# A change to a kernel

A Trainium2 kernel in raw Bass. Each change is traced through the code before it is run; then its result is given, and at the end why.

## The inputs

From the reference program:

~~~python
kernel_name = 'mk_conv_attn_hybrid_d2_conv_nhwc128_r2_56ab4b'
~~~

The reference program's inputs, by name, type and shape:

~~~text
x: float32 [2, 32, 32, 64]
L0_conv_w_qkv: float32 [64, 192]
L0_conv_b_qkv: float32 [192]
L0_conv_rpb: float32 [4, 13, 13]
L0_conv_w_proj: float32 [64, 64]
L0_conv_b_proj: float32 [64]
L1_attn_ln_weight: float32 [64]
L1_attn_ln_bias: float32 [64]
L1_ffn_ffn_w1: float32 [33, 19, 64, 256]
L1_ffn_ffn_b1: float32 [33, 19, 256]
L1_ffn_ffn_w2: float32 [33, 19, 256, 64]
L1_ffn_ffn_b2: float32 [33, 19, 64]
L1_ffn_wq: float32 [33, 19, 64, 64]
L1_ffn_wk: float32 [33, 19, 64, 64]
L1_ffn_wv: float32 [33, 19, 64, 64]
L1_ffn_wo: float32 [33, 19, 64, 64]
L1_ffn_attn_mask: bool [33, 19]
L1_ffn_ffn_mask: bool [33, 19]
~~~

## The kernel

This version passes the check below. Parts that the changes do not touch are left out, as marked.

~~~python
import concourse.bass as bass
from concourse import mybir
from concourse.alu_op_type import AluOpType as ALU
from contextlib import ExitStack
F32 = mybir.dt.float32
F32R = mybir.dt.float32r
I32 = mybir.dt.int32
U32 = mybir.dt.uint32
U8 = mybir.dt.uint8
ACT = mybir.ActivationFunctionType
AX = mybir.AxisListType
B, IMG, C = 2, 32, 64
N = IMG * IMG
NT = N // 128
NH, KW = 4, 7
HD = C // NH
RW = 2 * KW - 1
WIN = KW * IMG
OUTSIDE = 1.0e30
NB, NOPS = 33, 19
HID = 256
DEAD = 1000.0
OF_OP = 4096
WORD = 1 << 18
FIRST, REST = {}, {}
# ... lines 26 to 33 left out
REC = {"w1": (0, HID), "w2": (HID, HID + 2 * C), "b1": (HID + 2 * C, HID + 2 * C + 2), "b2": (HID + 2 * C + 2, HID + 2 * C + 3)}
NREC = HID + 2 * C + 3
PAD = IMG
def laid_out(i):
# ... lines 38 to 41 left out
    def put(name, v):
        to, cols = (first, FIRST) if name in FIRST else (rest, REST)
        lo, hi = cols[name]
        to[:v.shape[0], lo:hi] = v.reshape(v.shape[0], hi - lo)
    def diagonal(w):
        w = w.reshape(C, -1, C)
        out = np.zeros((B, C, w.shape[1], B, C), np.float32)
        for b in range(B):
            out[b, :, :, b, :] = w
        return out.reshape(B * C, -1)
# ... lines 52 to 63 left out
    put("qkb", np.tile(i["L0_conv_b_qkv"][:2 * C].reshape(2, C).T, (B, 1)))
    put("vb", i["L0_conv_b_qkv"][2 * C:].reshape(C, 1))
    for name, key in (("pb", "L0_conv_b_proj"), ("lnw", "L1_attn_ln_weight"), ("lnb", "L1_attn_ln_bias")):
# ... lines 67 to 74 left out
    return {
        "x_tok": np.ascontiguousarray(x.transpose(2, 1, 0, 3)),
        "x_chan": np.ascontiguousarray(i["x"].reshape(B, N, C).transpose(0, 2, 1).reshape(B * C, N)),
        "first": first, "rest": rest, "rec": rec,
        "rpb": np.pad(i["L0_conv_rpb"].reshape(NH, RW * RW)[:, ::-1], ((0, 0), (PAD, PAD))),
        "masks": np.stack([i["L1_ffn_attn_mask"].T.reshape(-1), i["L1_ffn_ffn_mask"].T.reshape(-1)])[None],
        "keys": (OF_OP * np.arange(NOPS, dtype=np.float32)[:, None] + 4 * np.arange(NB, dtype=np.float32)[None]).reshape(1, -1),
        "wq": i["L1_ffn_wq"], "wk": i["L1_ffn_wk"], "wv": i["L1_ffn_wv"], "wo": i["L1_ffn_wo"],
    }
def first_row(r):
    return min(max(r - KW // 2, 0), IMG - KW)
ROWS = 8
GROUPS = IMG // ROWS
LANES = ROWS * IMG
def slot(r, kr):
    return kr - r + (KW // 2 if r // ROWS < GROUPS - 1 else KW - 1)
SLOTS = max(slot(r, first_row(r) + KW - 1) for r in range(IMG)) + 1
def key_rows(g, part):
    for kr in range(IMG):
        qs = [q for q in range(ROWS * g + part.start, ROWS * g + part.stop) if first_row(q) <= kr < first_row(q) + KW]
        if qs:
            yield kr, qs[0], len(qs)
def build(nc, x_tok, x_chan, first, rest, rec, rpb, masks, keys, wq, wk, wv, wo, out):
    ctx = ExitStack()
    with ctx:
        def sb(name, shape, dt=F32):
            return ctx.enter_context(nc.sbuf_tensor(name, shape, dt))
        def sem(name):
            return ctx.enter_context(nc.semaphore(name))
        sfirst = sb("sfirst", [128, FIRST["all"][1]])
        srest = sb("srest", [128, REST["all"][1]])
        def kc(name, rows=128):
            t, cols = (sfirst, FIRST) if name in FIRST else (srest, REST)
            lo, hi = cols[name]
            return t[0:rows, lo:hi]
        ident = kc("ident")
# ... lines 111 to 115 left out
        bias = sb("bias", [128, RW, IMG])
# ... lines 117 to 126 left out
        sneg = sb("sneg", [128, 4, WIN])
# ... lines 128 to 132 left out
        dinv = sb("dinv", [128, 2, B, ROWS, IMG])
# ... lines 134 to 151 left out
        stage = sb("stage", [128, NREC - HID])
        w1 = sb("w1", [128, HID])
        live = sb("live", [128, NREC - HID])
        w2l = live[:, 0:2 * C].rearrange("p (k d) -> p k d", k=2)
        b1l = live[:, 2 * C:2 * C + 2]
        b2l = live[:, 2 * C + 2:2 * C + 3]
        aw = sb("aw", [128, 4, B, C])
        m8 = sb("m8", [1, 2, NB * NOPS], U8)
        z0 = sb("z0", [128, 2])
        mx8 = sb("mx8", [1, 8])
        base = sb("base", [1, NOPS * NB])
        past = sb("past", [1, NB])
        chosen = sb("chosen", [1, NOPS])
        best = sb("best", [1, NOPS])
        word = sb("word", [1, 1])
        step_i = sb("step_i", [1, 1], I32)
        step_f = sb("step_f", [1, 1])
        ctl = sb("ctl", [1, 1], I32)
        sims = [big, sim1]
        spare = probT[:, :, :, :, :].rearrange("p g r b w -> p (g r b w)")
# ... lines 172 to 176 left out
        xn = kT[:, :].rearrange("p (t b c) -> p t b c", **tokens)
        flatp = prob[:, :, :].rearrange("p i w -> p (i w)")
        t2 = flatp[:, 0:N].rearrange("p (t b c) -> p t b c", **tokens)
        mf = flatp[0:1, N:N + 2 * NB * NOPS].rearrange("u (i n) -> u i n", i=2)
        xchan = flatp[:, 0:N]
        rawbias = sim1[:, 0:RW * IMG].rearrange("p (d k) -> p d k", d=RW)
        code = dinv[0:1, :, :, :, :].rearrange("u g b r w -> u (g b r w)")[:, 0:NOPS * NB]
        ahead = sneg[0:1, :, :].rearrange("u i w -> u (i w)")[:, 0:NOPS * NB]
        t1b = cen[:, :, :, :]
        y = vbd[:, NT:2 * NT, :, :]
        xc = vbd[:, 2 * NT:3 * NT, :, :].rearrange("p t b c -> p b t c")
        H = att[:, :]
# ... lines 189 to 193 left out
        PS = ctx.enter_context(nc.psum_tensor("PS", [128, 8 * 512], F32))
        def bank(i, n=1):
            return PS[:, 512 * i:512 * (i + n)]
        token0, row0 = bank(7)[:, 0:2], bank(7)[0:1, C:2 * C]
        d_x = [sem("d_x0"), sem("d_x1")]
        d_first, d_rest, d_xtok, d_rpb = sem("d_first"), sem("d_rest"), sem("d_xtok"), sem("d_rpb")
        d_mask, d_w1, d_wr, d_aw, d_out = sem("d_mask"), sem("d_w1"), sem("d_wr"), sem("d_aw"), sem("d_out")
# ... lines 201 to 204 left out
        pe_hT, pe_row, pe_h, pe_oT = sem("pe_hT"), sem("pe_row"), sem("pe_h"), sem("pe_oT")
# ... lines 206 to 216 left out
        decided, rest_live = sem("decided"), sem("rest_live")
# ... lines 218 to 229 left out
        NQ = 2
        HALF = N // NQ
        def pending(eng, reg):
            return eng.snap(eng.snap(reg, min_val=0, max_val=WORD - 1) % OF_OP, min_val=0, max_val=OF_OP - 1)
        def hold(eng, s, value):
            eng.wait_ge(s, value)
            eng.sem_inc(held, 1)
        block = ctx.enter_context(nc.Block())
        @block.sync
        def _(sp):
            for j in range(NQ):
                sp.dma_start(xchan[:, HALF * j:HALF * j + HALF], x_chan[:, HALF * j:HALF * j + HALF]).then_inc(d_x[j], 16)
            sp.dma_start(sfirst[:, :], first).then_inc(d_first, 16)
            for h in range(NH):
                src = bass.AP(rpb.tensor, rpb.offset + h * (RW * RW + 2 * PAD) + PAD + (KW - 1) - (IMG - 1),
                              [[1, IMG], [RW, RW], [1, IMG]])
                sp.dma_start(rawbias[IMG * h:IMG * h + IMG, :, :], src).then_inc(d_rpb, 16)
            sp.dma_start(srest[:, :], rest).then_inc(d_rest, 16)
            sp.dma_start(xtok[:, :, :, :], x_tok).then_inc(d_xtok, 16)
            sp.dma_start(m8[:, :, :], masks).then_inc(d_mask, 16)
            sp.dma_start(base[:, :], keys).then_inc(d_mask, 16)
            n = sp.alloc_register("sp_n")
            nf = sp.alloc_register("sp_nf")
            na = sp.alloc_register("sp_na")
            for r in (n, nf, na):
                sp.reg_mov(r, 0)
            key = sp.alloc_register("sp_key")
            sp.wait_ge(decided, 1)
            sp.reg_load(key, ctl[0:1, 0:1])
            with sp.While(lambda: sp.snap(key) % OF_OP < 4 * NB):
                k = pending(sp, key)
                op = sp.snap(sp.snap(key) // OF_OP, min_val=0, max_val=NOPS - 1)
                row = sp.snap((k // 4) * NOPS + op, min_val=0, max_val=NB * NOPS - 1)
                with sp.If((k // 2) % 2 == 1):
                    done = sp.snap(nf)
                    sp.wait_ge(pe_zb[1], done * 4 + 1)
                    sp.dma_start(w1[:, :], rec[bass.ds(row, 1), :, 0:HID].rearrange("u p w -> (u p) w")).then_inc(d_w1, 16)
                    sp.wait_ge(rest_live, done + 1)
                    sp.dma_start(stage[:, :], rec[bass.ds(row, 1), :, HID:NREC].rearrange("u p w -> (u p) w")).then_inc(d_wr, 16)
                    sp.reg_add(nf, nf, 1)
                with sp.If(k % 2 == 1):
                    sp.wait_ge(pe_ay, sp.snap(na) * NQ + 1)
                    for i in range(4):
                        for b in range(B):
                            sp.dma_start(aw[C * b:C * b + C, i, b, :],
                                         aw_v[i][bass.ds(row, 1), :, :].rearrange("u c d -> (u c) d")).then_inc(d_aw, 16)
                    sp.reg_add(na, na, 1)
                sp.reg_add(n, n, 1)
# ... lines 278 to 284 left out
        def _(pool):
            made = [0]
            def then(ins):
                made[0] += 1
                ins.then_inc(pool_links, 1)
                pool.wait_ge(pool_links, made[0])
# ... lines 291 to 302 left out
            nc.gpsimd.tensor_tensor(xtok[:, :, :, :].rearrange("p t b c -> p (t b) c"),
                                    xtok[:, :, :, :].rearrange("p t b c -> p (t b) c"),
                                    brow[:, :].unsqueeze(1).broadcast_to([128, NT * B, C]), ALU.add).then_inc(pool_xb, 1)
            def diagonals(g):
                pool.wait_ge(dve_ri, g + 1)
                if g >= 2:
                    pool.wait_ge(pe_rb, g - 1)
                for b in range(B):
                    ins = nc.gpsimd.tensor_tensor(
                        dinv[:, g % 2, b, :, :],
                        kc("eye32").unsqueeze(1).broadcast_to([128, ROWS, IMG]),
                        prinv[:, ROWS * g:ROWS * g + ROWS, b].unsqueeze(2).broadcast_to([128, ROWS, IMG]), ALU.mult)
                ins.then_inc(pool_d, 1)
            def norm1(g):
# ... lines 317 to 328 left out
                if not last:
                    twice = [128, 4, 2, C]
                    nc.gpsimd.tensor_tensor(xn2[:, 2 * g:2 * g + 2, :, :].rearrange("p t b (k c) -> p (t b) k c", k=2),
                                            cen[:, 2 * g:2 * g + 2, :, :].rearrange(flat).unsqueeze(2).broadcast_to(twice),
                                            rs[:, 3, cols].unsqueeze(2).unsqueeze(3).broadcast_to(twice), ALU.mult).then_inc(pool_xn, 1)
                nc.gpsimd.tensor_tensor(a[:, 2 * g:2 * g + 2, :, :].rearrange(flat), cen[:, 2 * g:2 * g + 2, :, :].rearrange(flat),
                                        rs[:, 2, cols].unsqueeze(2).broadcast_to(wide), ALU.mult).then_inc(pool_a, 1)
# ... lines 336 to 346 left out
            def half(j):
                return slice(4 * j, 4 * j + 4), slice(4 * B * j, 4 * B * j + 4 * B, B)
            def inverse_root(n, cols):
                pool.wait_ge(dve_ve0, n)
                then(nc.gpsimd.tensor_tensor(rstd[:, cols], sd[:, 0, cols], minus_half[:, 0:1].broadcast_to([128, NT // 2]), ALU.pow))
# ... lines 352 to 364 left out
        def _(pe):
            pe.sem_inc(pe_ay, 1)
            pe.sem_inc(pe_zb[1], 1)
            def keep_clock(n, to=bank(5), of=srest[:, 0:512]):
                for _ in range(n):
                    nc.tensor.matmul(to[:, 0:of.shape[1]], of[:, 0:128], of, start=True, stop=True)
# ... lines 371 to 384 left out
            def values(r):
                for h in range(NH):
                    ins = nc.tensor.matmul(bank(0, 2)[IMG * h:IMG * h + IMG, IMG * r:IMG * r + IMG],
                                           gnT[:, IMG * r:IMG * r + IMG],
                                           wqkv[:, 2, :].rearrange("p (b c) -> p b c", b=B)[:, :, HD * h:HD * h + HD],
                                           start=True, stop=True)
                if r % 16 == 15:
                    ins.then_inc(pe_v, 1)
            RING = (2, 3, 7)
            def scores(r):
                if r >= len(RING):
                    pe.wait_ge(dve_s, B * (r - len(RING) + 1))
                elif r == 2:
                    pe.wait_ge(act_k, 2)
                for b in range(B):
                    ins = nc.tensor.matmul(bank(RING[r % 3])[:, 256 * b:256 * b + WIN],
                                           qbd[:, r, b, :, :].rearrange("p h w -> p (h w)"),
                                           kT[:, IMG * first_row(r):IMG * first_row(r) + WIN],
                                           start=True, stop=True)
                ins.then_inc(pe_s, 1)
# ... lines 405 to 432 left out
            def project(g):
                pe.wait_ge(dve_att, g + 1)
                if g < GROUPS - 1:
                    pe.wait_ge(act_rb, g + 1)
                else:
                    pe.wait_ge(dve_t1, g)
                for t in (2 * g, 2 * g + 1):
                    ins = nc.tensor.matmul(bank(6)[:, LANES + 128 * (t % 2):LANES + 128 * (t % 2) + 128],
                                           att[:, 128 * t:128 * t + 128], wpr, start=True, stop=True)
                ins.then_inc(pe_pr, 1)
            def normal_tokens(j):
                if j == 0:
                    pe.wait_ge(pool_xn, 2)
                else:
                    pe.wait_ge(pool_xn, 3)
                    pe.wait_ge(dve_xn, 1)
                for b in range(B):
                    for t in range(4 * j, 4 * j + 4):
                        to = bank(b) if j == 0 else bank(7 - b)
                        ins = nc.tensor.transpose(to[:, 128 * (t % 4):128 * (t % 4) + 128], xn2[:, t, b, :], ident)
                    ins.then_inc(pe_nT, 1)
# ... lines 454 to 514 left out
            def similarities(b, m):
                i = NT * b + m
                if m == 0:
                    pe.wait_ge(dve_xa, NQ * (b + 1))
                    pe.wait_ge(act_xa, B + b + 1)
                if i >= 2:
                    pe.wait_ge(act_e, i - 1)
                for part, lhs in enumerate((xh, xl)):
                    for j in range(NQ):
                        ins = nc.tensor.matmul(bank(2 + 2 * (i % 2) + j), lhs[:, b, 128 * m:128 * m + 128],
                                               xa[:, b, HALF * j:HALF * j + HALF], start=part == 0, stop=part == 1)
                ins.then_inc(pe_sim, 1)
            def row_norms(b, j):
                pe.wait_ge(dve_rinv, NQ * b + j + 1)
                if b == 1:
                    pe.wait_ge(act_e, B * NT)
                for t in range(4 * j, 4 * j + 4):
                    ins = nc.tensor.matmul(bank(2 * b + j)[:, 128 * (t % 4):128 * (t % 4) + 128],
                                           rinv[:, NT * b + t:NT * b + t + 1].broadcast_to([128, 128]), ident, start=True, stop=True)
                ins.then_inc(pe_rB, 1)
# ... lines 535 to 548 left out
            def to_tokens(b, j, to):
                pe.wait_ge(act_us, NQ * b + j + 1)
                for t in range(4 * j, 4 * j + 4):
                    ins = nc.tensor.matmul(to[:, C * t:C * t + C], us[:, b, 128 * t:128 * t + 128], kc("fold"),
                                           start=True, stop=True)
                ins.then_inc(pe_y, 1)
# ... lines 555 to 600 left out
                    keep_clock(1)
                else:
                    keep_clock(1)
            with pe.While(lambda: pe.snap(key) % OF_OP < 4 * NB):
                k = pending(pe, key)
                with pe.If(k % 2 == 1):
                    done, have = pe.snap(na), pe.snap(hv)
# ... lines 608 to 643 left out
                    for j in range(NQ):
                        nc.tensor.matmul(bank(6 - j), aw[:, 3, :, :].rearrange("p b c -> p (b c)"),
                                         ao[:, HALF * j:HALF * j + HALF], start=True, stop=True).then_inc(pe_ay, 1)
                    pe.reg_add(na, na, 1)
                    pe.reg_add(hv, hv, 1)
                with pe.If((k // 2) % 2 == 0):
                    hold(pe, h_half[0], pe.snap(hv))
                    nc.tensor.transpose(bank(1)[0:1, 0:C], H[0:C, 0:1], ident[0:C, 0:C]).then_inc(pe_row, 1)
                with pe.If((k // 2) % 2 == 1):
                    done = pe.snap(nf)
                    have = pe.snap(hv)
                    def hidden(j, mc):
                        for b in range(B):
                            nc.tensor.matmul(bank(4 * j + 2 * mc + b), w1[C * b:C * b + C, 128 * mc:128 * mc + 128],
                                             H[C * b:C * b + C, HALF * j:HALF * j + HALF],
                                             start=True, stop=True).then_inc(pe_zb[b], 1)
                    def new_state(j, mc):
                        for b in range(B):
                            ins = nc.tensor.matmul(bank(4 * j)[C * b:C * b + C, :], w2l[:, mc, :], z[:, j, b, mc, :],
                                                   start=mc == 0, stop=mc == 1)
                        if mc == 1:
                            ins.then_inc(pe_h, 1)
# ... lines 666 to 669 left out
                                               start=True, stop=True)
                    ins.then_inc(pe_z0, 1)
                    hidden(0, 0)
                    hold(pe, rest_live, done + 2)
                    pe.wait_ge(act_z0, done + 1)
                    for kc_ in range(2):
                        nc.tensor.matmul(row0, z0[:, kc_:kc_ + 1], w2l[:, kc_, :], start=kc_ == 0, stop=False)
                    nc.tensor.matmul(row0, b2l[:, :], ident[:, 0:C], start=False, stop=True).then_inc(pe_row, 1)
                    hidden(0, 1)
                    hold(pe, h_half[1], have)
                    hidden(1, 0)
                    hold(pe, decided, pe.snap(n) + 2)
                    hidden(1, 1)
                    for j in range(NQ):
                        for mc in range(2):
                            pe.wait_ge(act_z, done * 5 + 2 * j + mc + 1 + (j == 1 and mc == 1))
                            if (j, mc) != (1, 1):
                                pe.wait_ge(dve_z, done * 3 + 2 * j + mc + 1)
                            new_state(j, mc)
                    pe.reg_add(nf, nf, 1)
# ... lines 690 to 701 left out
        def _(act):
            act.sem_inc(act_ap, 1)
            act.wait_ge(d_first, 16)
            def have_table(n, f):
                nc.scalar.activation(warm[:, n:n + 1], kc("pairavg")[:, 0:1], f)
            have_table(0, ACT.Sqrt)
# ... lines 708 to 711 left out
            def queries(j, h):
                rows = slice(IMG // 2 * j, IMG // 2 * (j + 1))
                ins = nc.scalar.activation(qbd[0:C, rows, 0, h, :], bank(4 + j)[0:C, :].rearrange("p (r w) -> p r w", w=IMG),
                                           ACT.Identity, scale=kc("qmask", C)[:, h:h + 1], bias=qbm[0:C, h:h + 1])
                if h == NH - 1:
                    ins.then_inc(act_q, 1)
            def values(c, h):
                if h == 0:
                    act.wait_ge(pe_v, c + 1)
                if (c, h) == (0, 0):
                    act.wait_ge(zeroed, 2)
                part = slice(IMG * h, IMG * h + IMG)
                ins = nc.scalar.activation(vbd[part, 16 * c:16 * c + 16, :, HD * h:HD * h + HD],
                                           bank(c)[part, :].rearrange("p (r b d) -> p r b d", b=B, d=HD), ACT.Copy)
                if h == NH - 1:
                    ins.then_inc(act_v, 1)
            def divisors(g):
                act.wait_ge(pe_rb, g + 1)
                if g >= 2:
                    act.wait_ge(dve_att, g - 1)
                nc.scalar.activation(rbs[:, g % 2, :], bank(7 if g == GROUPS - 1 else 6)[:, 0:LANES], ACT.Copy).then_inc(act_rb, 1)
            def high(n):
                act.wait_ge(pe_nT, n + 1)
                j, b = n // B, n % B
                of, cols = bank(b) if j == 0 else bank(7 - b), slice(HALF * j, HALF * j + HALF)
                nc.scalar.activation(xh[:, b, cols], of, ACT.Copy).then_inc(act_xh, 1)
                act.wait_ge(act_xh, n + 1)
                nc.scalar.activation(xa[0:C, b, cols], xh[0:C, b, cols].bitcast(F32), ACT.Copy).then_inc(act_xa, 1)
# ... lines 740 to 742 left out
            for j in range(NQ):
                act.wait_ge(pe_k, j + 1)
                nc.scalar.activation(kT[:, HALF * j:HALF * j + HALF], bank(6 + j), ACT.Identity,
                                     bias=qkb[:, 1:2]).then_inc(act_k, 1)
            for i in range(B * IMG):
                if i < 8 and i % 2 == 0:
# ... lines 749 to 754 left out
                nc.scalar.activation(prob[:, i // 4 % 3, WIN * (i % 4):WIN * (i % 4) + WIN], sneg[:, i % 4, :], ACT.Exp,
                                     scale=-1.0, bias=nmax[:, i:i + 1], accum_out=psumr[:, i:i + 1]).then_inc(act_p, 1)
                if i in range(8, 16) and i % 2:
                    values(0, (i - 8) // 2)
# ... lines 759 to 772 left out
            def expsim(b, m):
                i = NT * b + m
                act.wait_ge(pe_sim, i + 1)
                nc.scalar.activation(sims[b][:, N * m:N * m + N], bank(2 + 2 * (i % 2), 2), ACT.Exp, scale=2.0,
                                     accum_out=rsum[:, i:i + 1]).then_inc(act_e, 1)
            def expcol(b, m):
                i = NT * b + m
                act.wait_ge(dve_r, i + 1)
                if b == 0:
                    if m >= 4:
                        act.wait_ge(pe_u, m - 3)
                    to, of = ff[:, m % 4, :], rr[:, m % 4, :]
                else:
                    to, of = big[:, N * m:N * m + N], sim1[:, N * m:N * m + N]
                nc.scalar.activation(to, of, ACT.Exp, accum_out=csum[:, i:i + 1]).then_inc(act_f, 1)
            def take_sums(b, j):
                act.wait_ge(pe_u, NT if b == 0 else NT + j + 1)
                nc.scalar.activation(us[:, b, HALF * j:HALF * j + HALF], bank(6 - 2 * b + j), ACT.Copy).then_inc(act_us, 1)
            def root(n, j):
                act.wait_ge(dve_ve1, n + 1)
                cols = slice(4 * B * j + 1, 4 * B * j + 4 * B, B)
                nc.scalar.activation(sd[:, 1, cols], sd[:, 0, cols], ACT.Sqrt).then_inc(act_sqrt, 1)
# ... lines 795 to 819 left out
            act.wait_ge(decided, 1)
            act.reg_load(key, ctl[0:1, 0:1])
            root(3, 1)
            with act.While(lambda: act.snap(key) % OF_OP < 4 * NB):
                k = pending(act, key)
                with act.If(k % 2 == 1):
                    with act.Fori(0, NT):
# ... lines 827 to 832 left out
                    act.nop()
                with act.If((k // 2) % 2 == 1):
                    done = act.snap(nf)
                    have_table(4, ACT.Relu)
                    hold(act, rest_live, done + 2)
                    act.wait_ge(pe_z0, done + 1)
                    for mc in range(2):
                        ins = nc.scalar.activation(z0[:, mc:mc + 1], token0[:, mc:mc + 1], ACT.Relu, bias=b1l[:, mc:mc + 1])
                    ins.then_inc(act_z0, 1)
                    for i, (j, b, mc) in enumerate(((0, 0, 0), (0, 0, 1), (1, 0, 0), (1, 0, 1), (1, 1, 1))):
                        act.wait_ge(pe_zb[b], done * 4 + (i + 1 if b == 0 else 5))
                        nc.scalar.activation(z[:, j, b, mc, :], bank(4 * j + 2 * mc + b), ACT.Relu,
                                             bias=b1l[:, mc:mc + 1]).then_inc(act_z, 1)
                    act.wait_ge(pe_h, done * NQ + 2)
                    nc.scalar.activation(H[:, HALF:2 * HALF], bank(4), ACT.Identity, bias=b2l[:, 0:1]).then_inc(h_half[1], 1)
                    act.reg_add(nf, nf, 1)
                act.reg_add(n, n, 1)
# ... lines 850 to 852 left out
        def _(dve):
            links = [0]
            def link(ins):
                links[0] += 1
                ins.then_inc(chain, 1)
                dve.wait_ge(chain, links[0])
# ... lines 859 to 870 left out
            dve.wait_ge(dve_avg, 1)
            v.tensor_tensor(gtmp[:, 1:2], gtmp[:, 1:2], gmv[:, 1:2], ALU.add).then_inc(dve_avg, 1)
            dve.wait_ge(d_first, 16)
            v.tensor_scalar(qbm[:, :], kc("qmask"), qkb[:, 0:1], None, ALU.mult).then_inc(dve_qb, 1)
            dve.wait_ge(pe_avg, 2)
            v.tensor_scalar(gtmp[:, 2:3], bank(2)[:, 1:2], 1e-5, None, ALU.add).then_inc(dve_var, 1)
            dve.wait_ge(act_sd, 1)
            link(v.reciprocal(gtmp[:, 4:5], gtmp[:, 3:4]))
            for j in range(NQ):
                v.tensor_scalar(gnT[:, HALF * j:HALF * j + HALF], xchan[:, HALF * j:HALF * j + HALF], bank(2)[:, 0:1],
                                gtmp[:, 4:5], ALU.subtract, ALU.mult).then_inc(dve_gn, 1)
            dve.wait_ge(d_rpb, 16 * NH)
            backwards = bass.AP(rawbias.tensor, rawbias.offset + RW * IMG - 1, [rawbias.ap[0], [-IMG, RW], [-1, IMG]])
# ... lines 884 to 886 left out
            def queries(j, h):
                rows = slice(IMG // 2 * j, IMG // 2 * (j + 1))
                if h == 0:
                    dve.wait_ge(pe_q, j + 1)
                ins = v.tensor_scalar(qbd[C:2 * C, rows, 1, h, :],
                                      bank(4 + j)[C:2 * C, :].rearrange("p (r w) -> p r w", w=IMG),
                                      qkb[C:2 * C, 0:1], kc("qmask")[C:2 * C, NH + h:NH + h + 1], ALU.add, ALU.mult)
                if h == NH - 1:
                    ins.then_inc(dve_q, 1)
# ... lines 896 to 898 left out
            dve.wait_ge(pe_vb, 1)
            v.tensor_tensor(brow[:, :], kc("pb"), bank(1)[:, 0:C], ALU.add).then_inc(dve_brow, 1)
            def shifted_scores(i):
                r = i // B
                d = first_row(r) - r + KW - 1
                dve.wait_ge(pe_s, r + 1)
                if i >= 4:
                    dve.wait_ge(act_p, i - 3)
                v.tensor_tensor_reduce(out=sneg[:, i % 4, :],
                                       in0=bank((2, 3, 7)[r % 3])[:, 256 * (i % B):256 * (i % B) + WIN],
                                       in1=bias[:, d:d + KW, :].rearrange("p d k -> p (d k)"), scale=1.0, scalar=3.0e38,
                                       op0=ALU.add, op1=ALU.min, accum_out=nmax[:, i:i + 1]).then_inc(dve_s, 1)
            def flip(c):
                g = c // 4
# ... lines 913 to 928 left out
            def normalise(g):
                dve.wait_ge(pe_pv, g + 1)
                dve.wait_ge(act_rb, g + 1)
                v.tensor_tensor(att[:, LANES * g:LANES * g + LANES], bank(4 + g % 2)[:, 0:LANES], rbs[:, g % 2, :],
                                ALU.mult).then_inc(dve_att, 1)
            def residual(g):
                dve.wait_ge(pe_pr, g + 1)
                dve.wait_ge(pool_xb, 1)
                v.tensor_tensor(t1[:, 2 * g:2 * g + 2, :, :].rearrange("p t b c -> p (t b c)"),
                                bank(6)[:, LANES:LANES + 2 * 128],
                                xtok[:, 2 * g:2 * g + 2, :, :].rearrange("p t b c -> p (t b c)"), ALU.add).then_inc(dve_t1, 1)
            def token_stats(src, cols):
                for t, b in cols:
                    ins = v.bn_stats(bst[:, B * t + b, :], src[:, t, b, :])
                link(ins)
                for t, b in cols:
                    ins = v.bn_aggr(mv[:, B * t + b, :], bst[:, B * t + b, :])
                link(ins)
            EPS = 1e-5
            def norm1_stats(g):
                dve.wait_ge(dve_t1, g + 1)
                token_stats(t1, [(t, b) for t in (2 * g, 2 * g + 1) for b in range(B)])
                cols = slice(4 * g, 4 * g + 4)
                v.tensor_scalar(rs[:, 0, cols], mv[:, cols, 1], EPS, None, ALU.add)
                v.tensor_scalar(rs[:, 1, cols], mv[:, cols, 1], float(C), EPS * 1e-24, ALU.mult, ALU.max)
                dve.drain()
                dve.sem_inc(dve_rs, 1)
            def low(n):
                j, b = n // B, n % B
                dve.wait_ge(act_xh, n + 1)
                src, cols = bank(b) if j == 0 else bank(7 - b), slice(HALF * j, HALF * j + HALF)
                link(v.tensor_tensor(xl[:, b, cols], src, xh[:, b, cols].bitcast(F32), ALU.subtract))
                v.tensor_copy(xa[C:2 * C, b, cols], xl[C:2 * C, b, cols].bitcast(F32)).then_inc(dve_xa, 1)
            def diagonals(g):
                dve.wait_ge(dve_ri, g + 1)
                dve.wait_ge(pe_rb, g - 1)
                for b in range(B):
                    ins = v.tensor_tensor(dinv[:, g % 2, b, :, :], kc("eye32").unsqueeze(1).broadcast_to([128, ROWS, IMG]),
                                          prinv[:, ROWS * g:ROWS * g + ROWS, b].unsqueeze(2).broadcast_to([128, ROWS, IMG]), ALU.mult)
                ins.then_inc(dve_d, 1)
# ... lines 969 to 1000 left out
            for b in range(B):
                for j in range(NQ):
                    low(B * j + b)
            dve.wait_ge(d_mask, 32)
            link(v.tensor_copy(mf[:, :, :], m8[:, :, :]))
            link(v.scalar_tensor_tensor(mf[0:1, 0, :], mf[0:1, 1, :], 2.0, mf[0:1, 0, :], ALU.mult, ALU.add))
            link(v.tensor_scalar(mf[0:1, 1, :], mf[0:1, 0, :], 0.0, DEAD, ALU.is_equal, ALU.mult))
            link(v.tensor_tensor(mf[0:1, 0, :], mf[0:1, 0, :], mf[0:1, 1, :], ALU.add))
            link(v.tensor_tensor(code[:, :], mf[0:1, 0, :], base[:, :], ALU.add))
            def best_of(keys_):
                link(v.tensor_reduce(best[:, :], keys_.rearrange("u (o s) -> u o s", s=NB), AX.X, ALU.min))
                link(v.tensor_scalar(best[:, :], best[:, :], 1.0 / WORD, None, ALU.mult))
            best_of(code[:, :])
            def inverse_sums(b, j):
                dve.wait_ge(act_e, NT * b + 4 * j + 4)
                at = slice(NT * b + 4 * j, NT * b + 4 * j + 4)
                v.reciprocal(rinv[:, at], rsum[:, at]).then_inc(dve_rinv, 1)
            def rows(b, m):
                if b == 0 and m >= 4:
                    dve.wait_ge(pe_u, m - 3)
                of = sims[b][:, N * m:N * m + N]
                v.tensor_tensor(rr[:, m % 4, :] if b == 0 else of, of, bank(2 * b, 2), ALU.mult).then_inc(dve_r, 1)
            def columns(b, m):
                i = NT * b + m
                dve.wait_ge(act_f, i + 1)
                link(v.reciprocal(cinv[:, i:i + 1], csum[:, i:i + 1]))
                v.tensor_scalar(xc[:, b, m, :], a[:, m, b, :], cinv[:, i:i + 1], None, ALU.mult).then_inc(dve_xc, 1)
            for j in range(NQ):
                inverse_sums(0, j)
# ... lines 1030 to 1039 left out
            def keep(b, tiles, of):
                n = len(tiles)
                t = slice(tiles[0], tiles[0] + n)
                link(v.scalar_tensor_tensor(y[:, t, b, :], of[:, C * t.start:C * t.stop].rearrange("p (t c) -> p t c", c=C), -0.1,
                                            a[:, t, b, :], ALU.mult, ALU.add))
            def variances(src, b, tiles, eps, signal):
                token_stats(src, [(t, b) for t in tiles])
                cols = slice(B * tiles[0] + b, B * tiles[-1] + b + 1, B)
                v.tensor_scalar(sd[:, 0, cols], mv[:, cols, 1], eps, None, ALU.add).then_inc(signal, 1)
            def half(j):
                return range(4 * j, 4 * j + 4)
# ... lines 1051 to 1065 left out
            def normed(j, of, n):
                tiles = half(j)
                cols = slice(4 * B * j + 1, 4 * B * j + 4 * B, B)
                dve.wait_ge(pe_y, NQ + j + 1)
                keep(1, tiles, of)
                variances(y, 1, tiles, 1e-6, dve_ve1)
                for t in tiles:
                    ins = v.scalar_tensor_tensor(y[:, t, 1, :], y[:, t, 1, :], mv[:, B * t + 1, 0:1], kc("lnw"), ALU.subtract, ALU.mult)
                dve.wait_ge(act_sqrt, n)
                link(v.reciprocal(rstd[:, cols], sd[:, 1, cols]))
                for t in tiles:
                    ins = v.scalar_tensor_tensor(t2[:, t, 1, :], y[:, t, 1, :], rstd[:, B * t + 1:B * t + 2], t1b[:, t, 1, :],
                                                 ALU.mult, ALU.add)
                link(ins)
                variances(t2, 1, tiles, 1e-5, dve_ve1)
                at = slice(4 * j, 4 * j + 4)
                v.tensor_tensor(y[:, at, 1, :], t2[:, at, 1, :], mv[:, cols, 0].unsqueeze(2).broadcast_to([128, 4, C]), ALU.subtract)
                dve.wait_ge(act_sqrt, n + 1)
                link(v.reciprocal(rstd[:, cols], sd[:, 1, cols]))
                ins = v.tensor_tensor(xn[:, at, 1, :], y[:, at, 1, :], rstd[:, cols].unsqueeze(2).broadcast_to([128, 4, C]), ALU.mult)
                ins.then_inc(dve_h0, 1)
            def decide(row):
                dve.drain()
                v.max(mx8[:, :], row)
                dve.drain()
                v.scalar_tensor_tensor(chosen[:, :], row, mx8[0:1, 0:1], best[:, :], ALU.is_lt, ALU.max)
                dve.drain()
                v.tensor_reduce(word[:, :], chosen[:, :], AX.X, ALU.min)
                dve.drain()
                v.tensor_scalar(ctl[:, :], word[:, :], float(WORD), None, ALU.mult).then_inc(decided, 1)
            def past_steps():
                dve.drain()
                v.tensor_scalar(step_i[:, :], ctl[:, :], OF_OP - 1, None, ALU.bitwise_and)
                dve.drain()
                v.tensor_copy(step_f[:, :], step_i[:, :])
                dve.drain()
                v.tensor_scalar(past[:, :], base[:, 0:NB], step_f[0:1, 0:1], DEAD, ALU.is_le, ALU.mult)
                dve.drain()
                v.tensor_tensor(ahead[:, :].rearrange("u (o s) -> u o s", s=NB), code[:, :].rearrange("u (o s) -> u o s", s=NB),
                                past[:, :].unsqueeze(1).broadcast_to([1, NOPS, NB]), ALU.add)
            def steps_ahead():
                dve.drain()
                v.tensor_reduce(best[:, :], ahead[:, :].rearrange("u (o s) -> u o s", s=NB), AX.X, ALU.min)
                dve.drain()
                v.tensor_scalar(best[:, :], best[:, :], 1.0 / WORD, None, ALU.mult)
            dve.wait_ge(pool_h0, 1)
            decide(xn[0:1, 0, 0, 0:NOPS])
            dve.wait_ge(pool_t1b, 1)
            normed(0, bank(1), 1)
            dve.wait_ge(pool_t2, 2)
            variances(t2, 0, half(1), 1e-5, dve_ve0)
            normed(1, bank(6), 3)
            past_steps()
            steps_ahead()
            n, nf, na, nt, hv = (dve.alloc_register(f"dve_{s}") for s in ("n", "nf", "na", "nt", "hv"))
            for r in (n, nf, na, nt):
                dve.reg_mov(r, 0)
            dve.reg_mov(hv, 1)
            key = dve.alloc_register("dve_key")
            dve.reg_load(key, ctl[0:1, 0:1])
            dve.wait_ge(pe_hT, 2)
            v.tensor_copy(H[:, HALF:2 * HALF], bank(6)).then_inc(h_half[1], 1)
            with dve.While(lambda: dve.snap(key) % OF_OP < 4 * NB):
                k = pending(dve, key)
                with dve.If(k % 2 == 1):
                    done = dve.snap(na)
# ... lines 1132 to 1136 left out
                    with dve.Fori(0, NT) as t:
                        tiles = dve.snap(nt)
                        v.tensor_copy(aqs, aq[:, bass.ds(t * 128, 128)]).then_inc(dve_aqs, 1)
                        for b in range(B):
                            hold(dve, pe_asc, tiles * B + b + 1)
                            v.tensor_reduce(am_stat[:, 0:1], bank(0, 2), AX.X, ALU.max, negate=True)
                            dve.drain()
                            v.tensor_scalar(am_stat[:, 1:2], am_stat[:, 0:1], C ** -0.5, None, ALU.mult).then_inc(dve_amx, 1)
                            hold(dve, act_ap, tiles * B + b + 2)
                            v.reciprocal(am_stat[:, 3:4], am_stat[:, 2:3])
                            dve.drain()
                            v.tensor_scalar(ap_, ap_, am_stat[:, 3:4], None, ALU.mult).then_inc(dve_apn, 1)
                            hold(dve, pe_atr, tiles * B + b + 1)
                            v.tensor_copy(apt, bank(2, 2)).then_inc(dve_apt, 1)
# ... lines 1151 to 1158 left out
                with dve.If((k // 2) % 2 == 0):
                    hold(dve, pe_row, dve.snap(n) + 1)
                    decide(bank(1)[0:1, 0:NOPS])
                    past_steps()
                    steps_ahead()
                with dve.If((k // 2) % 2 == 1):
                    done = dve.snap(nf)
                    hold(dve, d_wr, done * 16 + 16)
                    hold(dve, h_half[1], dve.snap(hv))
                    v.tensor_copy(live[:, :], stage[:, :]).then_inc(rest_live, 1)
                    dve.drain()
                    hold(dve, pe_row, dve.snap(n) + 1)
                    decide(row0[:, 0:NOPS])
                    for i, (j, mc) in enumerate(((0, 0), (0, 1), (1, 0))):
                        dve.wait_ge(pe_zb[1], done * 4 + i + 2)
                        v.tensor_scalar(z[:, j, 1, mc, :], bank(4 * j + 2 * mc + 1), b1l[:, mc:mc + 1], 0.0,
                                        ALU.add, ALU.max).then_inc(dve_z, 1)
                    past_steps()
                    dve.wait_ge(pe_h, done * NQ + 1)
                    v.tensor_scalar(H[:, 0:HALF], bank(0), b2l[:, 0:1], None, ALU.add).then_inc(h_half[0], 1)
                    steps_ahead()
                    dve.reg_add(nf, nf, 1)
# ... lines 1181 to 1183 left out
            for j in range(NQ):
                dve.wait_ge(pe_oT, j + 1)
                v.tensor_tensor(cen[:, 4 * j:4 * j + 4, :, :].rearrange("p t b c -> p (t b c)"), bank(2 + j),
                                t2[:, 4 * j:4 * j + 4, :, :].rearrange("p t b c -> p (t b c)"), ALU.add).then_inc(dve_o, 1)
def kernel(**inputs):
    import numpy as _np
# ... lines 1190 to 1194 left out
    for name, v in laid_out({k: _np.asarray(v) for k, v in inputs.items()}).items():
        v = _np.ascontiguousarray(v)
        arrays[f"in_{name}_dram"] = v
        args.append(nc.dram_tensor(f"in_{name}_dram", v.shape, _mybir.dt.from_np(v.dtype), kind="ExternalInput").ap())
    args.append(nc.dram_tensor("out_dram", (128, NT, B, C), F32, kind="ExternalOutput").ap())
# ... lines 1200 to 1203 left out
~~~

## The check

Each version is built for the chip and then run in the instruction-level simulator with its race detector on. The run must end, and the outputs must be finite and agree with the reference within bounds. A version can fail by a data race, a semaphore race, a deadlock, NaN or inf, wrong values, a read of memory that it has not written, or a refusal by the build. The simulator fills memory that was never written with NaN and refuses most reads of bytes that still belong to an earlier tile.

## Change 1, to the kernel above

~~~diff
--- before.py
+++ after.py
@@ -77,8 +77,9 @@
         "x_chan": np.ascontiguousarray(i["x"].reshape(B, N, C).transpose(0, 2, 1).reshape(B * C, N)),
         "first": first, "rest": rest, "rec": rec,
         "rpb": np.pad(i["L0_conv_rpb"].reshape(NH, RW * RW)[:, ::-1], ((0, 0), (PAD, PAD))),
-        "masks": np.stack([i["L1_ffn_attn_mask"].T.reshape(-1), i["L1_ffn_ffn_mask"].T.reshape(-1)])[None],
-        "keys": (OF_OP * np.arange(NOPS, dtype=np.float32)[:, None] + 4 * np.arange(NB, dtype=np.float32)[None]).reshape(1, -1),
+        "masks": np.stack([i["L1_ffn_attn_mask"].T, i["L1_ffn_ffn_mask"].T], 1),
+        "keys": np.stack([np.broadcast_to(4 * np.arange(NB, dtype=np.float32)[None], (NOPS, NB)),
+                          (OF_OP * np.arange(NOPS, dtype=np.float32)[:, None] + 4 * np.arange(NB, dtype=np.float32)[None]) / WORD], 1),
         "wq": i["L1_ffn_wq"], "wk": i["L1_ffn_wk"], "wv": i["L1_ffn_wv"], "wo": i["L1_ffn_wo"],
     }
 def first_row(r):
@@ -152,20 +153,25 @@
         stage = sb("stage", [128, NREC - HID])
         w1 = sb("w1", [128, HID])
         live = sb("live", [128, NREC - HID])
+        w2s = stage[:, 0:2 * C].rearrange("p (k d) -> p k d", k=2)
+        b1s = stage[:, 2 * C:2 * C + 2]
+        b2s = stage[:, 2 * C + 2:2 * C + 3]
         w2l = live[:, 0:2 * C].rearrange("p (k d) -> p k d", k=2)
         b1l = live[:, 2 * C:2 * C + 2]
         b2l = live[:, 2 * C + 2:2 * C + 3]
         aw = sb("aw", [128, 4, B, C])
-        m8 = sb("m8", [1, 2, NB * NOPS], U8)
+        m8 = sb("m8", [NOPS, 2, NB], U8)
+        mf = sb("mf", [NOPS, 2, NB])
         z0 = sb("z0", [128, 2])
         mx8 = sb("mx8", [1, 8])
-        base = sb("base", [1, NOPS * NB])
-        past = sb("past", [1, NB])
+        base = sb("base", [NOPS, 2, NB])
+        code = sb("code", [NOPS, NB])
+        ahead = sb("ahead", [NOPS, NB])
         chosen = sb("chosen", [1, NOPS])
-        best = sb("best", [1, NOPS])
         word = sb("word", [1, 1])
         step_i = sb("step_i", [1, 1], I32)
-        step_f = sb("step_f", [1, 1])
+        turn = sb("turn", [IMG, 4, IMG])
+        best = turn[0:1, 3, 0:NOPS]
         ctl = sb("ctl", [1, 1], I32)
         sims = [big, sim1]
         spare = probT[:, :, :, :, :].rearrange("p g r b w -> p (g r b w)")
@@ -177,11 +183,8 @@
         xn = kT[:, :].rearrange("p (t b c) -> p t b c", **tokens)
         flatp = prob[:, :, :].rearrange("p i w -> p (i w)")
         t2 = flatp[:, 0:N].rearrange("p (t b c) -> p t b c", **tokens)
-        mf = flatp[0:1, N:N + 2 * NB * NOPS].rearrange("u (i n) -> u i n", i=2)
         xchan = flatp[:, 0:N]
         rawbias = sim1[:, 0:RW * IMG].rearrange("p (d k) -> p d k", d=RW)
-        code = dinv[0:1, :, :, :, :].rearrange("u g b r w -> u (g b r w)")[:, 0:NOPS * NB]
-        ahead = sneg[0:1, :, :].rearrange("u i w -> u (i w)")[:, 0:NOPS * NB]
         t1b = cen[:, :, :, :]
         y = vbd[:, NT:2 * NT, :, :]
         xc = vbd[:, 2 * NT:3 * NT, :, :].rearrange("p t b c -> p b t c")
@@ -240,14 +243,14 @@
             for j in range(NQ):
                 sp.dma_start(xchan[:, HALF * j:HALF * j + HALF], x_chan[:, HALF * j:HALF * j + HALF]).then_inc(d_x[j], 16)
             sp.dma_start(sfirst[:, :], first).then_inc(d_first, 16)
+            sp.dma_start(m8[:, :, :], masks).then_inc(d_mask, 16)
+            sp.dma_start(base[:, :, :], keys).then_inc(d_mask, 16)
             for h in range(NH):
                 src = bass.AP(rpb.tensor, rpb.offset + h * (RW * RW + 2 * PAD) + PAD + (KW - 1) - (IMG - 1),
                               [[1, IMG], [RW, RW], [1, IMG]])
                 sp.dma_start(rawbias[IMG * h:IMG * h + IMG, :, :], src).then_inc(d_rpb, 16)
             sp.dma_start(srest[:, :], rest).then_inc(d_rest, 16)
             sp.dma_start(xtok[:, :, :, :], x_tok).then_inc(d_xtok, 16)
-            sp.dma_start(m8[:, :, :], masks).then_inc(d_mask, 16)
-            sp.dma_start(base[:, :], keys).then_inc(d_mask, 16)
             n = sp.alloc_register("sp_n")
             nf = sp.alloc_register("sp_nf")
             na = sp.alloc_register("sp_na")
@@ -670,18 +673,20 @@
                                                start=True, stop=True)
                     ins.then_inc(pe_z0, 1)
                     hidden(0, 0)
-                    hold(pe, rest_live, done + 2)
+                    hidden(0, 1)
+                    hold(pe, d_wr, done * 16 + 16)
                     pe.wait_ge(act_z0, done + 1)
                     for kc_ in range(2):
-                        nc.tensor.matmul(row0, z0[:, kc_:kc_ + 1], w2l[:, kc_, :], start=kc_ == 0, stop=False)
-                    nc.tensor.matmul(row0, b2l[:, :], ident[:, 0:C], start=False, stop=True).then_inc(pe_row, 1)
-                    hidden(0, 1)
+                        nc.tensor.matmul(row0, z0[:, kc_:kc_ + 1], w2s[:, kc_, :], start=kc_ == 0, stop=False)
+                    nc.tensor.matmul(row0, b2s[:, :], ident[:, 0:C], start=False, stop=True).then_inc(pe_row, 1)
                     hold(pe, h_half[1], have)
                     hidden(1, 0)
                     hold(pe, decided, pe.snap(n) + 2)
                     hidden(1, 1)
                     for j in range(NQ):
                         for mc in range(2):
+                            if (j, mc) == (0, 0):
+                                pe.wait_ge(rest_live, done + 2)
                             pe.wait_ge(act_z, done * 5 + 2 * j + mc + 1 + (j == 1 and mc == 1))
                             if (j, mc) != (1, 1):
                                 pe.wait_ge(dve_z, done * 3 + 2 * j + mc + 1)
@@ -820,6 +825,7 @@
             act.wait_ge(decided, 1)
             act.reg_load(key, ctl[0:1, 0:1])
             root(3, 1)
+            have_table(4, ACT.Exp)
             with act.While(lambda: act.snap(key) % OF_OP < 4 * NB):
                 k = pending(act, key)
                 with act.If(k % 2 == 1):
@@ -833,12 +839,12 @@
                     act.nop()
                 with act.If((k // 2) % 2 == 1):
                     done = act.snap(nf)
-                    have_table(4, ACT.Relu)
-                    hold(act, rest_live, done + 2)
+                    hold(act, d_wr, done * 16 + 16)
                     act.wait_ge(pe_z0, done + 1)
                     for mc in range(2):
-                        ins = nc.scalar.activation(z0[:, mc:mc + 1], token0[:, mc:mc + 1], ACT.Relu, bias=b1l[:, mc:mc + 1])
+                        ins = nc.scalar.activation(z0[:, mc:mc + 1], token0[:, mc:mc + 1], ACT.Relu, bias=b1s[:, mc:mc + 1])
                     ins.then_inc(act_z0, 1)
+                    hold(act, rest_live, done + 2)
                     for i, (j, b, mc) in enumerate(((0, 0, 0), (0, 0, 1), (1, 0, 0), (1, 0, 1), (1, 1, 1))):
                         act.wait_ge(pe_zb[b], done * 4 + (i + 1 if b == 0 else 5))
                         nc.scalar.activation(z[:, j, b, mc, :], bank(4 * j + 2 * mc + b), ACT.Relu,
@@ -1001,16 +1007,15 @@
             for b in range(B):
                 for j in range(NQ):
                     low(B * j + b)
+            link(v.memset(turn[:, :, :], 0.0))
             dve.wait_ge(d_mask, 32)
             link(v.tensor_copy(mf[:, :, :], m8[:, :, :]))
-            link(v.scalar_tensor_tensor(mf[0:1, 0, :], mf[0:1, 1, :], 2.0, mf[0:1, 0, :], ALU.mult, ALU.add))
-            link(v.tensor_scalar(mf[0:1, 1, :], mf[0:1, 0, :], 0.0, DEAD, ALU.is_equal, ALU.mult))
-            link(v.tensor_tensor(mf[0:1, 0, :], mf[0:1, 0, :], mf[0:1, 1, :], ALU.add))
-            link(v.tensor_tensor(code[:, :], mf[0:1, 0, :], base[:, :], ALU.add))
-            def best_of(keys_):
-                link(v.tensor_reduce(best[:, :], keys_.rearrange("u (o s) -> u o s", s=NB), AX.X, ALU.min))
-                link(v.tensor_scalar(best[:, :], best[:, :], 1.0 / WORD, None, ALU.mult))
-            best_of(code[:, :])
+            link(v.scalar_tensor_tensor(mf[:, 0, :], mf[:, 1, :], 2.0, mf[:, 0, :], ALU.mult, ALU.add))
+            link(v.tensor_scalar(mf[:, 1, :], mf[:, 0, :], 0.0, None, ALU.is_equal))
+            link(v.scalar_tensor_tensor(mf[:, 0, :], mf[:, 0, :], 1.0 / WORD, mf[:, 1, :], ALU.mult, ALU.add))
+            link(v.tensor_tensor(code[:, :], mf[:, 0, :], base[:, 1, :], ALU.add))
+            link(v.tensor_reduce(turn[0:NOPS, 2, 0:1], code[:, :], AX.X, ALU.min))
+            link(v.transpose(turn[:, 3, :], turn[:, 2, :]))
             def inverse_sums(b, j):
                 dve.wait_ge(act_e, NT * b + 4 * j + 4)
                 at = slice(NT * b + 4 * j, NT * b + 4 * j + 4)
@@ -1088,26 +1093,24 @@
                 dve.drain()
                 v.max(mx8[:, :], row)
                 dve.drain()
-                v.scalar_tensor_tensor(chosen[:, :], row, mx8[0:1, 0:1], best[:, :], ALU.is_lt, ALU.max)
+                v.scalar_tensor_tensor(chosen[:, :], row, mx8[0:1, 0:1], best, ALU.is_lt, ALU.max)
                 dve.drain()
                 v.tensor_reduce(word[:, :], chosen[:, :], AX.X, ALU.min)
                 dve.drain()
                 v.tensor_scalar(ctl[:, :], word[:, :], float(WORD), None, ALU.mult).then_inc(decided, 1)
-            def past_steps():
+            def steps_ahead():
                 dve.drain()
                 v.tensor_scalar(step_i[:, :], ctl[:, :], OF_OP - 1, None, ALU.bitwise_and)
                 dve.drain()
-                v.tensor_copy(step_f[:, :], step_i[:, :])
+                v.tensor_copy(turn[0:1, 0, :], step_i[0:1, 0:1].broadcast_to([1, IMG]))
                 dve.drain()
-                v.tensor_scalar(past[:, :], base[:, 0:NB], step_f[0:1, 0:1], DEAD, ALU.is_le, ALU.mult)
+                v.transpose(turn[:, 1, :], turn[:, 0, :])
                 dve.drain()
-                v.tensor_tensor(ahead[:, :].rearrange("u (o s) -> u o s", s=NB), code[:, :].rearrange("u (o s) -> u o s", s=NB),
-                                past[:, :].unsqueeze(1).broadcast_to([1, NOPS, NB]), ALU.add)
-            def steps_ahead():
+                v.scalar_tensor_tensor(ahead[:, :], base[:, 0, :], turn[0:NOPS, 1, 0:1], code[:, :], ALU.is_le, ALU.max)
                 dve.drain()
-                v.tensor_reduce(best[:, :], ahead[:, :].rearrange("u (o s) -> u o s", s=NB), AX.X, ALU.min)
+                v.tensor_reduce(turn[0:NOPS, 2, 0:1], ahead[:, :], AX.X, ALU.min)
                 dve.drain()
-                v.tensor_scalar(best[:, :], best[:, :], 1.0 / WORD, None, ALU.mult)
+                v.transpose(turn[:, 3, :], turn[:, 2, :])
             dve.wait_ge(pool_h0, 1)
             decide(xn[0:1, 0, 0, 0:NOPS])
             dve.wait_ge(pool_t1b, 1)
@@ -1115,8 +1118,6 @@
             dve.wait_ge(pool_t2, 2)
             variances(t2, 0, half(1), 1e-5, dve_ve0)
             normed(1, bank(6), 3)
-            past_steps()
-            steps_ahead()
             n, nf, na, nt, hv = (dve.alloc_register(f"dve_{s}") for s in ("n", "nf", "na", "nt", "hv"))
             for r in (n, nf, na, nt):
                 dve.reg_mov(r, 0)
@@ -1125,6 +1126,7 @@
             dve.reg_load(key, ctl[0:1, 0:1])
             dve.wait_ge(pe_hT, 2)
             v.tensor_copy(H[:, HALF:2 * HALF], bank(6)).then_inc(h_half[1], 1)
+            steps_ahead()
             with dve.While(lambda: dve.snap(key) % OF_OP < 4 * NB):
                 k = pending(dve, key)
                 with dve.If(k % 2 == 1):
@@ -1159,7 +1161,6 @@
                 with dve.If((k // 2) % 2 == 0):
                     hold(dve, pe_row, dve.snap(n) + 1)
                     decide(bank(1)[0:1, 0:NOPS])
-                    past_steps()
                     steps_ahead()
                 with dve.If((k // 2) % 2 == 1):
                     done = dve.snap(nf)
@@ -1167,13 +1168,13 @@
                     hold(dve, h_half[1], dve.snap(hv))
                     v.tensor_copy(live[:, :], stage[:, :]).then_inc(rest_live, 1)
                     dve.drain()
-                    hold(dve, pe_row, dve.snap(n) + 1)
-                    decide(row0[:, 0:NOPS])
                     for i, (j, mc) in enumerate(((0, 0), (0, 1), (1, 0))):
                         dve.wait_ge(pe_zb[1], done * 4 + i + 2)
                         v.tensor_scalar(z[:, j, 1, mc, :], bank(4 * j + 2 * mc + 1), b1l[:, mc:mc + 1], 0.0,
                                         ALU.add, ALU.max).then_inc(dve_z, 1)
-                    past_steps()
+                        if i == 0:
+                            hold(dve, pe_row, dve.snap(n) + 1)
+                            decide(row0[:, 0:NOPS])
                     dve.wait_ge(pe_h, done * NQ + 1)
                     v.tensor_scalar(H[:, 0:HALF], bank(0), b2l[:, 0:1], None, ALU.add).then_inc(h_half[0], 1)
                     steps_ahead()
~~~

### Trace

1. Hunks in order.
- `masks` becomes [19,2,33]. `keys` becomes [19,2,33]: plane 0 is 4s, plane 1 is (4096o+4s)/WORD.
- New views `w2s`, `b1s`, `b2s` lie over `stage`. `m8`, `base`, `mf`, `code`, `ahead` are laid op-per-partition, and `turn` is [32,4,32] with `best` as its row 3. `past` and `step_f` go, as do the aliases of `code`, `ahead` and `mf`.
- SP issues the `d_mask` loads earlier.
- PE moves `hidden(0, 1)` up, reads `w2s`/`b2s` after `d_wr`, and waits on `rest_live` later.
- ACT loads an Exp table before the loop, reads `b1s` after `d_wr`, and holds `rest_live` after `z0`.
- DVE builds `code` on a new scale, merges `past_steps` into `steps_ahead`, and puts `decide` after the first `z` piece.
- The `While` conditions are changed in no hunk.

2. Shapes and space. `i["L1_ffn_attn_mask"].T` is [19,33], and stacking on axis 1 gives [19,2,33], matching `m8`; `base` matches `keys` likewise. Per partition the new buffers take about a thousand bytes, while the old `base` (2508 bytes) and `m8` (1254 bytes) shrink. The footprint falls.

3. Is `turn` read before it is written? `link(v.memset(turn[:, :, :], 0.0))` covers all four planes, and link waits on its completion. `turn[0:NOPS, 2, 0:1]` then receives the minima, and `v.transpose(turn[:, 3, :], turn[:, 2, :])` is one 32×32 block, the size for which the Trainium skill's Vector engine page gives a DVE transpose. Row 0 of plane 3 then holds the 19 minima. For the step, row 0 of plane 0 is a broadcast, so column 0 of plane 1 holds the step on partitions 0..31, and the scalar `turn[0:NOPS, 1, 0:1]` is written. Drains separate the dependent steps.

4. Can SP overwrite `stage` while PE or ACT reads it? In FFN trip 0, ACT reads `b1s` and raises `act_z0`; PE waits for that, reads `w2s` and `b2s`, and raises `pe_row`. DVE's `decide` waits on `pe_row` before raising `decided`. SP can know the next key only from a later `ctl`; its reload lies in lines 278 to 284, which are left out. On the printed gate `hold(pe, decided, pe.snap(n) + 2)` the protocol is one decision per trip. DVE's own read of `stage` is covered by `sp.wait_ge(rest_live, done + 1)`. Nothing printed is unordered here.

5. Is `live` read before its new contents arrive? ACT's first `b1l` read follows `hold(act, rest_live, done + 2)`, and PE's first `w2l` read follows `pe.wait_ge(rest_live, done + 2)` at (0,0). DVE drains after its copy. Overwriting the previous `live` waits for `h_half[1]`, which ACT raises after `pe_h` at done*2+2. Closed.

6. Banks. `hidden(0, 1)` writes banks 2 and 3 earlier. Their previous FFN readers are ACT `z` and DVE `z`, and the previous trip's `new_state` waited on both. In attention, bank (2,2) is read by `v.tensor_copy(apt, bank(2, 2))`, which raises `dve_apt`; PE's consuming lines are left out. `row0` is in bank 7, while `hidden(1, 0)` writes banks 4 and 5; `hidden(1, 1)`, which reaches bank 7, stays behind `decided`.

7. Is there a wait cycle within one FFN trip? With done=0, `pe_zb[1]` starts at 1. `hidden(0, 0)` brings it to 2, meeting DVE's i=0 wait; `hidden(0, 1)` brings it to 3. PE then needs `d_wr` at 16 and `act_z0` at 1, and ACT needs `d_wr` and `pe_z0`. Neither needs DVE. `pe_row` lets DVE decide, `decided` lets PE run `hidden(1, 1)`, and the remaining waits follow. No cycle inside a trip.

8. Does the loop still end? This is a question of the numbers in `ctl`. In the old version a dead step was `mf + DEAD`, that is key + 1000, divided later by WORD = 262144. A finished op o then gave 4096o + at least 1000, and `key % OF_OP < 4 * NB` compared at least 1000 with 132 and went false. Ops below the maximum got 1 from `ALU.is_lt`, which exceeded every best, so the minimum was the winning op's own key.

9. The new numbers. `v.tensor_scalar(mf[:, 1, :], mf[:, 0, :], 0.0, None, ALU.is_equal)` gives 1.0 for a dead step, and the next line adds it unscaled. A live step has code (4096o+4s+m)/WORD, at most (73728+131)/262144, about 0.28. A dead one has 1 + (4096o+4s)/WORD. Passed steps become `max(is_le, code)`, at least 1.0, and exactly 1.0 where the step was live.

10. Take a last trip at s=32 with m=2, op 3. `ctl` is 12288+130 = 12418, and `step_i` = 12418 & 4095 = 130. Plane 0 of `base` is 0..128, every entry at most 130, so all steps are passed and every best is at least 1.0. For op 3 the step just executed contributes max(1, 0.047) = 1.0, so its best is 1.0. In `decide`, losing ops give max(1, best) and the winner max(0, best); all are at least 1 and the minimum is 1.0. `word` = 1.0 and `ctl` = 1.0 × 262144 = 262144.

11. The condition is then 262144 % 4096. Since 262144 = 64 × 4096, the remainder is 0, and 0 < 132 is true. The loop goes on with k = 0 where it had to stop. An earlier ending meets the same number: if the winner has no live step left, its best is at least 1, while any loser with a live step left gives exactly 1.0. Even a value such as 1 + 4096o/WORD has remainder 0. No printed path yields a remainder of 132 or more: live codes reach at most 131, and all dead minima come from s=0 or from 1.0.

12. What follows? All engines read the same `ctl`, so all enter the trip with k = 0. PE takes the `(k // 2) % 2 == 0` branch, and DVE decides again. In the `steps_ahead` after the dead decision, 262144 & 4095 = 0, so only step 0 counts as passed: live steps are offered again and the sequence restarts. This repeats without end, since the steps restart at every ending. Meanwhile `pending` snaps with `max_val=WORD - 1`, and SP's `op` is 64 against `max_val=NOPS - 1`; whether the builder emits a run-time check for these is not visible. With k = 0 SP issues no load from that row.

13. Must an ending be reached? Each decision takes a live step strictly later than the current one, among 33, so a dead decision arrives after at most 33 trips, whatever the data. The old version left its loop only that way.

14. Weighing. The buffer and semaphore rearrangement closes on the printed lines. The dead marker moved from 1000 in the step field to 1.0, a multiple of `OF_OP` once scaled, and the unchanged `While` tests cannot see it. That is certain on every schedule. The forecast is a run that never leaves the routing loop and times out; a range check on the key or on `op` is the less likely form.

Verdict before the run: it deadlocks (chance of passing: 5 in 100).

### Result

The version failed with a data race.

~~~text
RaceCondition: Single-core race (core 0)
WRITE(ctl) without proper synchronization with prior op READ(ctl) which is SP_sequencer instruction #56, but this WRITE is only synchronized with SP_sequencer instructions through #49.
Prior Instruction I-159 :  SP TensorLoad out=[R[SP_sp_key]] in=[dt.int32@ctl_set:[[1, 1], [1, 1]]] 
Current Instruction I-2451 : DVE TensorScalarPtr out=[dt.int32@ctl_set:[[1, 1], [1, 1]]] in=[dt.float32@word_set:[[1, 1], [1, 1]], 262144] op0=AluOpType.mult reverse0=False op1=AluOpType.bypass reverse1=False apply_transpose=False is_tensor_scalar_addr=False is_scalar_tensor_tensor=False is_tensor_tensor_scan=False negate_second_output=False  update:S[decided]++1
~~~

## Trying a fix

Steps 10 to 12 found it: dead `word` 1.0 gives `ctl` 262144, remainder 0, so a k = 0 trip runs. There SP issues no load, leaving DVE's I-2451 write unordered after SP's #56 read (I-159); #49 is likely the preceding trip's last load.

~~~diff
--- before.py
+++ after.py
@@ -1098,5 +1098,5 @@
                 v.tensor_reduce(word[:, :], chosen[:, :], AX.X, ALU.min)
                 dve.drain()
-                v.tensor_scalar(ctl[:, :], word[:, :], float(WORD), None, ALU.mult).then_inc(decided, 1)
+                v.tensor_scalar(ctl[:, :], word[:, :], float(WORD), float(WORD - 1), ALU.mult, ALU.min).then_inc(decided, 1)
             def steps_ahead():
                 dve.drain()
~~~

Every dead `word` is at least 1.0, so `ctl` becomes 262143, whose remainder 4095 fails every `While` test and fits `max_val=WORD - 1`. Live keys reach at most 73859 and stay unchanged. No further decision follows the dead one. In live FFN trips DVE still waits on `d_wr`, issued after SP's read. No buffer or count is added; the remaining risk is an ordering or value fault in later trips. Chance of passing: 88 in 100.

The patched version passed the check.

The pass bears out that the end key caused the race; the patched version was not run on a chip. The clamp cures the fault, keeps the whole change, adds no wait and leaves live keys alone. "Steps 10 to 12 found it" credits too much: they found the k = 0 trip, while step 12 expected it to repeat and named no race. The reading of #49 leans on left-out lines and stays unconfirmed.

## Why change 1 failed

The rule is from the code and the Trainium skill's architecture page: engines run independent streams, and only semaphores order them.

Before the change the end key kept a remainder of at least 1000, so no trip followed the final decision. A live step has mask bits 1 to 3, so SP issues a load in every real trip. In an FFN trip `hold(dve, d_wr, done * 16 + 16)` puts DVE behind that DMA, and so behind SP's earlier key load. In an attention-only trip PE's wait on the `aw` loads, in left-out lines, likely does the same.

With k = 0, on the printed lines DVE waits only for `pe_row` and PE for `h_half[0]`; neither follows SP's latest key load. That this is the first bogus trip is likely; the message does not name it.

A chip would be harmed: the code would not stop at the ending, and SP could load a different key from the others.

The trace in hindsight. Steps 9 to 11 correctly found the faulty end marker. Step 12's sentence "With k = 0 SP issues no load from that row" is true, but the step treated this as harmless. It also followed the loop on "without end", which the run did not reach. Its sentence "All engines read the same `ctl`, so all enter the trip with k = 0" holds for the first such trip only if SP's read comes in time, and nothing printed makes SP read `ctl` before DVE's `decide` in that trip rewrites it. Step 14's forecast of a time-out rests on the same assumption.

Step 4 checked `stage` against SP but never asked what orders SP's read of `ctl` before the next `decide`. The k = 0 branch has only `hold(dve, pe_row, dve.snap(n) + 1)`, while the FFN branch begins with `d_wr`, which SP's DMA raises. The race can therefore come as early as the first bogus trip.

Step 12's second worry, `op` = 64 against `max_val=NOPS - 1`, does not arise in the patched version: its end key is 262143, and the loop is left before `op` is formed.

To carry over. When a change re-encodes the end marker of a loop that several engines share, test the marker against each unchanged loop condition; if an extra trip results, check which semaphore edges vanish on its path, such as a skipped DMA that ordered a control word's read before its rewrite.
